# Pacing writes on the Pool queue around the scatter and gather DMAs of the expert layers, with a scratch tile for them

A Trainium2 kernel in raw Bass, reviewed for correctness before it was run.

## The reference

~~~python
import numpy as np
import jax
import jax.numpy as jnp
def _softmax(x, axis=-1):
    return jax.nn.softmax(x, axis=axis)
def _gelu(x):
    return jax.nn.gelu(x, approximate=True)
def _silu(x):
    return jax.nn.silu(x)
def _sigmoid(x):
    return jax.nn.sigmoid(x)
def _layernorm(x, axis=-1, eps=1e-05):
    m = jnp.mean(x, axis=axis, keepdims=True)
    v = jnp.var(x, axis=axis, keepdims=True)
    return (x - m) / jnp.sqrt(v + eps)
def _scatter_add(tgt, idx, src, axis=0):
    return tgt.at[idx].add(src)
def _segment_sum(src, seg, n):
    return jax.ops.segment_sum(src, seg, n)
kernel_name = 'mk_hybrid_d1_jaxref_r8_8c02e3'
def setup_inputs(seed: int=0):
    np.random.seed(seed)
    _w = jnp.asarray
    def _L0_attn_a_setup():
        import jax, jax.numpy as jnp
        import numpy as np
        DIM = 128
        HEADS = 16
        HEAD_DIM = DIM // HEADS
        ROPE_BASE = 500000.0
        SCALE = HEAD_DIM ** (-0.5)
        def _rope_cos_sin(T, dtype=jnp.float32):
            inv_freq = 1.0 / ROPE_BASE ** (jnp.arange(0, HEAD_DIM, 2, dtype=jnp.float32) / HEAD_DIM)
            t = jnp.arange(T, dtype=jnp.float32)
            freqs = t[:, None] * inv_freq[None, :]
            emb = jnp.concatenate([freqs, freqs], axis=-1)
            return (jnp.cos(emb).astype(dtype), jnp.sin(emb).astype(dtype))
        def _rotate_half(x):
            x1, x2 = jnp.split(x, 2, axis=-1)
            return jnp.concatenate([-x2, x1], axis=-1)
        def _apply_rope(x, cos, sin):
            return x * cos + _rotate_half(x) * sin
        key = jax.random.key(seed)
        k1, k2, k3 = jax.random.split(key, 3)
        B, T = (4, 512)
        x = jax.random.normal(k1, (B, T, DIM), dtype=jnp.float32)
        W_qkv = jax.random.normal(k2, (DIM, 3 * DIM), dtype=jnp.float32) * DIM ** (-0.5)
        W_out = jax.random.normal(k3, (DIM, DIM), dtype=jnp.float32) * DIM ** (-0.5)
        return {'x': x, 'W_qkv': W_qkv, 'W_out': W_out}
    _L0_attn_a_in = _L0_attn_a_setup()
    def _L0_attn_b_setup():
        import jax, jax.numpy as jnp
        import numpy as np
        D_MODEL = 128
        N_HEAD = 16
        HEAD_DIM = D_MODEL // N_HEAD
        EPS = 1e-06
        B, T = (4, 128)
        def _eml(x, agg, eps=EPS):
            return jnp.log(jnp.abs(x) + eps) - jnp.log(agg + eps)
        def _split_heads(t):
            b, s, _ = t.shape
            return t.reshape(b, s, N_HEAD, HEAD_DIM).transpose(0, 2, 1, 3)
        key = jax.random.key(seed)
        k0, k1, k2, k3 = jax.random.split(key, 4)
        x = jax.random.normal(k0, (B, T, D_MODEL), dtype=jnp.float32)
        bound = 0.1 / np.sqrt(D_MODEL)
        w_qkv = jax.random.uniform(k1, (3 * D_MODEL, D_MODEL), jnp.float32, -bound, bound)
        w_ky = jax.random.uniform(k2, (D_MODEL, D_MODEL), jnp.float32, -bound, bound)
        w_proj = jax.random.uniform(k3, (D_MODEL, D_MODEL), jnp.float32, -bound, bound)
        return {'x': x, 'w_qkv': w_qkv, 'w_ky': w_ky, 'w_proj': w_proj}
    _L0_attn_b_in = _L0_attn_b_setup()
    def _L0_ffn_setup():
        import jax, jax.numpy as jnp
        import numpy as np
        H = 128
        I = 256
        E = 8
        TOP_K = 2
        NUM_SHARED = 1
        key = jax.random.key(seed)
        ks = jax.random.split(key, 9)
        s = 0.02
        x = jax.random.normal(ks[0], (2, 256, H), dtype=jnp.float32)
        sg_w = jax.random.normal(ks[1], (I, H), dtype=jnp.float32) * s
        su_w = jax.random.normal(ks[2], (I, H), dtype=jnp.float32) * s
        sd_w = jax.random.normal(ks[3], (H, I), dtype=jnp.float32) * s
        router_w = jax.random.normal(ks[4], (E, H), dtype=jnp.float32) * s
        routing_bias = jnp.zeros((E,), dtype=jnp.float32)
        wg = jax.random.normal(ks[5], (E, I, H), dtype=jnp.float32) * s
        wu = jax.random.normal(ks[6], (E, I, H), dtype=jnp.float32) * s
        wd = jax.random.normal(ks[7], (E, H, I), dtype=jnp.float32) * s
        return {'x': x, 'sg_w': sg_w, 'su_w': su_w, 'sd_w': sd_w, 'router_w': router_w, 'routing_bias': routing_bias, 'wg': wg, 'wu': wu, 'wd': wd}
    _L0_ffn_in = _L0_ffn_setup()
    _d = {'L0_attn_a_x': _L0_attn_a_in['x'], 'L0_attn_a_W_qkv': _L0_attn_a_in['W_qkv'], 'L0_attn_a_W_out': _L0_attn_a_in['W_out'], 'L0_attn_b_w_qkv': _L0_attn_b_in['w_qkv'], 'L0_attn_b_w_ky': _L0_attn_b_in['w_ky'], 'L0_attn_b_w_proj': _L0_attn_b_in['w_proj'], 'L0_ffn_sg_w': _L0_ffn_in['sg_w'], 'L0_ffn_su_w': _L0_ffn_in['su_w'], 'L0_ffn_sd_w': _L0_ffn_in['sd_w'], 'L0_ffn_router_w': _L0_ffn_in['router_w'], 'L0_ffn_routing_bias': _L0_ffn_in['routing_bias'], 'L0_ffn_wg': _L0_ffn_in['wg'], 'L0_ffn_wu': _L0_ffn_in['wu'], 'L0_ffn_wd': _L0_ffn_in['wd']}
    _x0 = _d['L0_attn_a_x']
    _d['L0_attn_a_x'] = jax.random.normal(jax.random.fold_in(jax.random.key(seed), 1), (8, 512, 128), dtype=_x0.dtype)
    del _x0
    return _d
def reference(L0_attn_a_x, L0_attn_a_W_qkv, L0_attn_a_W_out, L0_attn_b_w_qkv, L0_attn_b_w_ky, L0_attn_b_w_proj, L0_ffn_sg_w, L0_ffn_su_w, L0_ffn_sd_w, L0_ffn_router_w, L0_ffn_routing_bias, L0_ffn_wg, L0_ffn_wu, L0_ffn_wd):
    def _L0_attn_a_ref(x, W_qkv, W_out):
        import jax, jax.numpy as jnp
        import numpy as np
        DIM = 128
        HEADS = 16
        HEAD_DIM = DIM // HEADS
        ROPE_BASE = 500000.0
        SCALE = HEAD_DIM ** (-0.5)
        def _rope_cos_sin(T, dtype=jnp.float32):
            inv_freq = 1.0 / ROPE_BASE ** (jnp.arange(0, HEAD_DIM, 2, dtype=jnp.float32) / HEAD_DIM)
            t = jnp.arange(T, dtype=jnp.float32)
            freqs = t[:, None] * inv_freq[None, :]
            emb = jnp.concatenate([freqs, freqs], axis=-1)
            return (jnp.cos(emb).astype(dtype), jnp.sin(emb).astype(dtype))
        def _rotate_half(x):
            x1, x2 = jnp.split(x, 2, axis=-1)
            return jnp.concatenate([-x2, x1], axis=-1)
        def _apply_rope(x, cos, sin):
            return x * cos + _rotate_half(x) * sin
        B, T, D = x.shape
        H, hd = (HEADS, HEAD_DIM)
        qkv = (x @ W_qkv).reshape(B, T, 3, H, hd).transpose(2, 0, 3, 1, 4)
        q, k, v = (qkv[0], qkv[1], qkv[2])
        cos, sin = _rope_cos_sin(T, q.dtype)
        q = _apply_rope(q, cos, sin)
        k = _apply_rope(k, cos, sin)
        q_feat = jax.nn.elu(q * SCALE) + 1.0
        k_feat = jax.nn.elu(k) + 1.0
        kv = jnp.einsum('bhtd,bhtv->bhdv', k_feat, v)
        k_sum = k_feat.sum(axis=2)
        denom = jnp.maximum(jnp.einsum('bhtd,bhd->bht', q_feat, k_sum), 1e-06)
        out = jnp.einsum('bhtd,bhdv->bhtv', q_feat, kv) / denom[..., None]
        out = out.transpose(0, 2, 1, 3).reshape(B, T, D)
        return out @ W_out
    def _L0_attn_b_ref(x, w_qkv, w_ky, w_proj):
        import jax, jax.numpy as jnp
        import numpy as np
        D_MODEL = 128
        N_HEAD = 16
        HEAD_DIM = D_MODEL // N_HEAD
        EPS = 1e-06
        B, T = (4, 128)
        def _eml(x, agg, eps=EPS):
            return jnp.log(jnp.abs(x) + eps) - jnp.log(agg + eps)
        def _split_heads(t):
            b, s, _ = t.shape
            return t.reshape(b, s, N_HEAD, HEAD_DIM).transpose(0, 2, 1, 3)
        b, t, _ = x.shape
        qkv = x @ w_qkv.T
        q, k, v = jnp.split(qkv, 3, axis=-1)
        q, k, v = (_split_heads(q), _split_heads(k), _split_heads(v))
        scale = 1.0 / np.sqrt(HEAD_DIM)
        L = jnp.einsum('bhqd,bhkd->bhqk', q, k) * scale
        mask = jnp.tril(jnp.ones((t, t), dtype=L.dtype))[None, None]
        k_y = _split_heads(x @ w_ky.T)
        L_y = jnp.einsum('bhqd,bhkd->bhqk', q, k_y) * scale
        agg = jnp.sum(jnp.exp(jnp.clip(L_y, -15.0, 15.0)) * mask, axis=-1, keepdims=True) + EPS
        r = _eml(L, agg)
        w = jax.nn.softplus(r) * mask
        A = w / (jnp.sum(w, axis=-1, keepdims=True) + EPS)
        out = jnp.einsum('bhqk,bhkd->bhqd', A, v)
        out = out.transpose(0, 2, 1, 3).reshape(b, t, D_MODEL)
        return out @ w_proj.T
    def _L0_ffn_ref(x, sg_w, su_w, sd_w, router_w, routing_bias, wg, wu, wd):
        import jax, jax.numpy as jnp
        import numpy as np
        H = 128
        I = 256
        E = 8
        TOP_K = 2
        NUM_SHARED = 1
        orig_shape = x.shape
        xt = x.reshape(-1, H)
        T = xt.shape[0]
        shared = jax.nn.silu(xt @ sg_w.T) * (xt @ su_w.T) @ sd_w.T
        shared = shared / NUM_SHARED
        logits = xt @ router_w.T + routing_bias
        probs = jax.nn.sigmoid(logits)
        topk_p, topk_idx = jax.lax.top_k(probs, TOP_K)
        topk_p = topk_p / jnp.sum(topk_p, axis=-1, keepdims=True)
        w = jnp.zeros((T, E), dtype=xt.dtype)
        w = w.at[jnp.arange(T)[:, None], topk_idx].add(topk_p)
        g = jnp.einsum('th,eih->tei', xt, wg)
        u = jnp.einsum('th,eih->tei', xt, wu)
        h = jax.nn.silu(g) * u
        y = jnp.einsum('tei,ehi->teh', h, wd)
        routed = jnp.einsum('te,teh->th', w, y)
        return (shared + routed).reshape(orig_shape)
    x = L0_attn_a_x
    x = x + _L0_attn_a_ref(_layernorm(x, axis=-1), L0_attn_a_W_qkv, L0_attn_a_W_out)
    x = x + _L0_ffn_ref(_layernorm(x, axis=-1), L0_ffn_sg_w, L0_ffn_su_w, L0_ffn_sd_w, L0_ffn_router_w, L0_ffn_routing_bias, L0_ffn_wg, L0_ffn_wu, L0_ffn_wd)
    x = x + _L0_attn_b_ref(_layernorm(x, axis=-1), L0_attn_b_w_qkv, L0_attn_b_w_ky, L0_attn_b_w_proj)
    x = x + _L0_ffn_ref(_layernorm(x, axis=-1), L0_ffn_sg_w, L0_ffn_su_w, L0_ffn_sd_w, L0_ffn_router_w, L0_ffn_routing_bias, L0_ffn_wg, L0_ffn_wu, L0_ffn_wd)
    return x
_drawn_inputs = setup_inputs
def setup_inputs(seed=0):
    import zlib
    import numpy as np
    out = dict(_drawn_inputs(seed))
    spreads = {'L0_ffn_routing_bias': (0.0, 0.8)}
    factors = {'L0_attn_b_w_qkv': 8.0,
     'L0_attn_b_w_ky': 8.0,
     'L0_attn_b_w_proj': 8.0,
     'L0_ffn_sg_w': 3.325,
     'L0_ffn_su_w': 3.231,
     'L0_ffn_sd_w': 3.201,
     'L0_ffn_router_w': 5.828,
     'L0_ffn_wg': 4.838,
     'L0_ffn_wu': 4.81,
     'L0_ffn_wd': 4.795}
    for name, (base, spread) in spreads.items():
        noise = np.random.default_rng([zlib.crc32(name.encode()), seed]).standard_normal(out[name].shape)
        drawn = base * np.exp(spread * noise) if base else spread * noise
        out[name] = jnp.asarray(drawn.astype(out[name].dtype))
    for name, factor in factors.items():
        out[name] = (out[name] * factor).astype(out[name].dtype)
    return out
~~~

## The kernel before

This version passed the check below.

Parts that the change does not touch are left out, as marked.

~~~python
from contextlib import ExitStack
import numpy as np
import concourse.bass as bass
from concourse import mybir
F32 = mybir.dt.float32
F32R = mybir.dt.float32r
I32 = mybir.dt.int32
ALU = mybir.AluOpType
ACT = mybir.ActivationFunctionType
AX = mybir.AxisListType
B, T, D = 8, 512, 128
H, HD = 16, 8
TT = T // 128
E, INNER = 9, 256
IC = INNER // 128
ROUTED = E - 1
SCALE = HD ** -0.5
LN_EPS = 1e-5
EPS = 1e-6
CLIP_LO, CLIP_HI = float(np.exp(np.float32(-15.0))), float(np.exp(np.float32(15.0)))
ROPE_BASE = 500000.0
GROUPS = H // 4
PARTS = 4
HALF = H // 2
OW = 32
SIZES_1, SIZES_2 = (3, 5), (6, 2)
MOST = TT * max(*SIZES_1, *SIZES_2)
def slots_of(batches):
    return (2 * batches * T + ROUTED * 127) // 128
SLOTS = slots_of(MOST // TT)
def shape_constants():
# ... lines 32 to 35 left out
    cos = np.tile(np.cos(emb), (1, H)).astype(np.float32)
    sin = np.tile(np.sin(emb) * sign, (1, H)).astype(np.float32)
# ... lines 38 to 46 left out
    tables["ones_s"] = np.tile((np.arange(OW)[None, :] // HD == np.arange(GROUPS)[:, None]).reshape(1, -1), (128, 1))
    tables["reaches"] = np.concatenate([np.triu(np.ones((128, 128))), np.ones((128, T - 128))], 1)
    tables["counts"] = np.tile(np.arange(1, T + 1), (128, 1))
    earlier = np.triu(np.ones((128, 128)), 1)
    tables["earlier"] = np.concatenate([earlier, np.ones((128, 128))], 1)
    tables["steps"] = np.tile(np.arange(MOST) * 128, (128, 1))
    tables["before"] = np.tile(np.tril(np.ones((ROUTED, ROUTED)), -1).reshape(1, -1), (128, 1))
    tables["slots"] = np.tile(np.arange(SLOTS), (128, 1))
    tables["choice_rank"] = np.tile(np.arange(ROUTED, 0, -1, dtype=np.float32), (128, 1))
    return {k: np.ascontiguousarray(v, dtype=np.float32).reshape(v.shape[0], -1) for k, v in tables.items()}
CONSTANTS = {"rope_q": 2 * T, "rope_k": 2 * TT * D, "identity": 128, "same_head": D, "head_mask": H,
# ... lines 58 to 60 left out
WEIGHTS = {"w_a": 6 * D, "b_q": D, "b_ky": D,
           "b_k": D, "b_v": D, "b_proj": D,
           "w_expert": E * 3 * INNER, "w_router": ROUTED, "router_bias": ROUTED}
def build(nc, x_in, ins, out):
    ctx = ExitStack()
    with ctx:
        def sb(name, shape, dtype=F32):
            return ctx.enter_context(nc.sbuf_tensor(name, shape, dtype))
        def sem(name):
            return ctx.enter_context(nc.semaphore(name))
        psum = ctx.enter_context(nc.psum_tensor("psum", [128, 8, 512], F32))
        def bank(n, width=512):
            return psum[:, n, 0:width]
        x_res = sb("x_res", [128, (B + 2) * TT * D])
        const = {k: sb(k, [128, w], F32R if k == "earlier" else F32) for k, w in CONSTANTS.items() if not k.startswith("rope")}
        w = {k: sb(k, [128, n]) for k, n in WEIGHTS.items()}
        ident = const["identity"]
        stats = sb("stats", [128, TT, 6])
        mean_var = sb("mean_var", [128, TT, 2])
        var_eps = sb("var_eps", [128, TT])
        neg_half = sb("neg_half", [128, TT])
        rstd = sb("rstd", [128, TT])
        x_hat = sb("x_hat", [128, TT, D])
        xT = sb("xT", [128, T])
        def xs(n, t=0, tiles=1):
            return x_res[:, bass.ds((n - 1) * (TT * D) + t * D, tiles * D)]
# ... lines 87 to 91 left out
        def start(eng, engine):
            for s, k in starts[engine]:
                eng.sem_inc(s, k)
        stacks = sb("stacks", [128, 4 * GROUPS * T], F32R)
        ring_a = sb("ring_a", [128, 12 * T])
        ring_b = sb("ring_b", [128, 12 * T])
        r_rows = sb("r_rows", [128, 8 * T])
        values = sb("values", [128, 2, TT, H, OW])
        eps_once, eps_twice = sb("eps_once", [128, 1]), sb("eps_twice", [128, 1])
        kv_bd = ring_b[:, 8 * T:8 * T + D + H]
        oT = sb("oT", [128, T])
        o_tok = sb("o_tok", [128, TT, D])
        den, rec = (ring_b[:, k * T:k * T + TT * H].rearrange("p (t h) -> p t h", t=TT) for k in (9, 10))
        def spare(width, counted=[8 * T]):
# ... lines 106 to 110 left out
        SETUP = 4
        first_loads = ["identity", "w_a", "rope_q", "rope_k", "same_head", "head_mask"]
        rest_loads = [k for k in [*const, *w] if k not in first_loads]
        class Norm:
# ... lines 115 to 132 left out
            def pool_rstd(self, p, n):
                p.wait_ge(self.var_ready, n + 1)
                nc.gpsimd.tensor_tensor(rstd[:], var_eps[:], neg_half[:], ALU.pow).then_inc(self.rstd_ready, 1)
            def vector_hat(self, v, n):
                v.wait_ge(self.rstd_ready, n + 1)
# ... lines 138 to 168 left out
        A_STEPS = range(1, B + 2)
        AHEAD = 2
# ... lines 171 to 274 left out
        def a_vector_step(v, b):
# ... lines 276 to 311 left out
            if b == 8:
                ffn_1.vector_stats(v, ffn_1.first_late)
        def attn_a_vector(v):
            a_stats(v, 1)
            na.vector_hat(v, 1)
            v.wait_ge(loaded_first, 16 * len(first_loads))
            a_rotate_q(v, 1)
            a_stats(v, 2)
            for b in A_STEPS:
                a_vector_step(v, b)
        def a_copy_output(a, b):
            a.wait_ge(a_oT, b)
            a.wait_ge(a_y, b - 1)
            nc.scalar.copy(oT[:], bank(7)).then_inc(a_oTc, 1)
        def a_exponential(a, b, n):
            a.wait_ge(a_min, 2 * b + n + 1)
            e = (q_exp, k_exp)[n]
            nc.scalar.activation(e, e, ACT.Exp).then_inc(a_exp, 1)
        def a_scalar_step(a, b):
            if b <= B:
                a.wait_ge(a_vm, b + 1)
                a.wait_ge(a_sum, b - 1)
                nc.scalar.copy(v_ones[:, b % 2, :, 0:D], tiles(bank(7))).then_inc(a_v, 1)
            if b < B:
                na.scalar_copy(a, b + 1, 7)
            if 1 <= b - AHEAD <= ffn_1.sizes[0]:
                ffn_1.scalar_hat(a, b - AHEAD)
            if b <= B:
                a_exponential(a, b, 1)
            if b == 6:
                ffn_1.scalar_exp(a, 0)
            if 1 <= b - AHEAD <= ffn_1.sizes[0]:
                ffn_1.scalar_parts(a, b - AHEAD)
            if b > 1:
                a_copy_output(a, b)
            if b < B:
                a_exponential(a, b + 1, 0)
        def attn_a_scalar(a):
            na.scalar_copy(a, 1, 7)
            a_exponential(a, 1, 0)
            for b in A_STEPS:
                a_scalar_step(a, b)
        def attn_a_pool(p):
            na.pool_rstd(p, 1)
            nc.gpsimd.memset(x_res[:, B * TT * D:], 0.0).then_inc(set_zero, 1)
            na.pool_rstd(p, 2)
            for b in range(1, B + 1):
                if b + 2 <= B:
                    na.pool_rstd(p, b + 2)
                if 1 <= b - AHEAD + 1 <= ffn_1.sizes[0]:
                    ffn_1.pool_rstd(p, b - AHEAD + 1)
                if b == 4:
                    p.wait_ge(loaded, 16 * len(rest_loads))
                    nc.gpsimd.tensor_copy(const["earlier"][:], earlier_room).then_inc(split_low, 1)
                if b in (5, 6):
                    g = b - 5
                    whole, high, low = w["w_expert"][:, g * INNER:(g + 1) * INNER], w_shared[:, g, 0, :], w_shared[:, g, 1, :]
                    nc.gpsimd.tensor_copy(high, whole).then_inc(split_high, 1)
                    p.wait_ge(split_high, g + 1)
                    nc.gpsimd.tensor_tensor(low, whole, high.bitcast(F32), ALU.subtract).then_inc(split_low, 1)
            ffn_1.send(p, 0)
        split_high, split_low, x_zeroed = sem("split_high"), sem("split_low"), sem("x_zeroed")
        x_sorted = [nc.dram_tensor(f"x_sorted{g}", (SLOTS * 128, D), F32, kind="Internal").ap() for g in range(2)]
        y_sorted = [nc.dram_tensor(f"y_sorted{g}", (SLOTS * 128, D), F32, kind="Internal").ap() for g in range(2)]
        w_shared = sb("w_shared", [128, 2, 2, INNER], F32R)
        x_rows = r_rows[:].rearrange("p (r t n) -> p r t n", r=B, t=TT)
        fetched = r_rows[:].rearrange("p (r a t n) -> p r a t n", r=4, a=2, t=TT)
        slot_rows = ring_a[:, 0:4 * T].rearrange("p (r s n) -> p r s n", r=4, s=4)
        x_turned = ring_a[:, 4 * T:6 * T].rearrange("p (r n) -> p r n", r=2)
        y_out = sb("y_out", [128, 2, 4, 128])
        silu_out = ring_b[:, 0:2 * T].rearrange("p (r n) -> p r n", r=2)
        hidden = ring_b[:, 4 * T:12 * T].rearrange("p (r n) -> p r n", r=8)
        hidden_turned = ring_b[:, 2 * T:4 * T].rearrange("p (r n) -> p r n", r=2)
        parts = sb("parts", [128, 2, 2, T], F32R)
        f_stats, f_mean_var = sb("f_stats", [128, TT, 6]), sb("f_mean_var", [128, TT, 2])
        f_var_eps, f_rstd, f_nbias, nbias = (sb(k, [128, TT]) for k in ("f_var_eps", "f_rstd", "f_nbias", "nbias"))
        chosen = sb("chosen", [128, MOST * ROUTED], F32R)
        rows_of = sb("rows_of", [128, 2, B * TT], I32)
        gate = sb("gate", [128, 2, B * TT])
        table = sb("table", [1, 2, SLOTS], I32)
        logit_room, route_room, best_room, choice_room = (spare(n * MOST) for n in (ROUTED, 4 * ROUTED, 6, 2 * ROUTED))
        above_room, place_room, row_f_room = (spare(n * MOST) for n in (ROUTED, ROUTED, 2))
        tile_count, tiles_before, tiles_to = (spare(ROUTED) for _ in range(3))
        before_part = spare(ROUTED * ROUTED).rearrange("p (a e) -> p a e", a=ROUTED)
        by_expert = lambda ap: ap.rearrange("p (t e) -> p t e", e=ROUTED)
        PRODUCTS = ((0, 0), (0, 1), (1, 0))
        CHOSEN, GATED, LINKS = 14, 18, 26
        TABLE_LINKS = 5
        SCALAR_LEAD = {1: -11, 2: -10, 4: -7, 6: -6, 8: -5, 10: -4, 11: -1}
        VECTOR_LEAD = {0: -12, 5: -3, 6: -6, 8: -5, 9: -2, 10: -4}
        TENSOR_LEAD = {3: -8, 5: -7, 7: -6, 9: -5}
        class NothingFollows:
            takes_rest = False
            def tensor_step(self, pe, n):
                pass
            def scalar_step(self, a, n):
                pass
            def vector_step(self, v, n):
                pass
            def pool_step(self, p, n):
                pass
        rows_back = [sem(f"rows_back{k}") for k in range(4)]
        x_loaded = [sem(f"x_loaded{k}") for k in range(4)]
        y_stored = [sem(f"y_stored{k}") for k in range(2)]
        class Experts:
            def __init__(self, name, previous, sizes, shared_first, shared_after, adds_after, led=False):
                self.previous, self.led, self.sizes = previous, led, sizes
                self.shared_first, self.shared_after, self.adds_after = shared_first, shared_after, adds_after
                self.following = NothingFollows()
                self.slots = [slots_of(s) for s in sizes]
                self.pairs = [(s + 1) // 2 for s in self.slots]
                self.quads = [(s + 3) // 4 for s in self.slots]
                self.all_pairs, self.all_quads = sum(self.pairs), sum(self.quads)
                self.first_late = sizes[0] + 1
                self.scored = B - self.first_late + 2
                (self.turned, self.logits, self.ranks, self.gate_up, self.quad_turned, self.h_turned, self.down,
                 self.shared_y) = (sem(f"{name}_{k}") for k in (
                     "turned", "logits", "ranks", "gate_up", "quad_turned", "h_turned", "down", "shared_y"))
                (self.hat, self.xT_ready, self.x_high, self.exp_ready, self.silu, self.quad_copied, self.h_copied,
                 self.quad_out) = (sem(f"{name}_{k}") for k in (
                     "hat", "xT_ready", "x_high", "exp_ready", "silu", "quad_copied", "h_copied", "quad_out"))
                (self.stats_done, self.mean_done, self.var_ready, self.bias_ready, self.x_low, self.logit_ready, self.chain,
                 self.table_link, self.hidden, self.shared_x, self.first_x, self.x) = (sem(f"{name}_{k}") for k in (
                     "stats_done", "mean_done", "var_ready", "bias_ready", "x_low", "logit_ready", "chain", "table_link", "hidden",
                     "shared_x", "first_x", "x"))
                self.rstd_ready, self.sent = sem(f"{name}_rstd_ready"), sem(f"{name}_sent")
                self.quads_earlier = previous.all_quads if led else 0
                self.batches_earlier = B if led else 0
                self.columns = {}
                self.items, self.down_bank, self.turn_bank_order = self.orders()
            def orders(self):
                items = [("shared", b, c) for b in self.shared_first for c in range(IC)]
                down = [("shared", b) for b in self.shared_first]
                turns = [("quad", 0)]
                for j in range(self.all_pairs):
                    items.append(("pair", j))
                    if j > 1 and j % 2 == 0:
                        down.append(("quad", j // 2 - 1))
                    if j % 2 == 0 and j // 2 + 1 < self.all_quads:
                        turns.append(("quad", j // 2 + 1))
                    for b in self.shared_after.get(j, ()):
                        items += [("shared", b, c) for c in range(IC)]
                        down.append(("shared", b))
                    if self.first_late <= self.batch_turned(j) <= B:
                        turns.append(("turn", self.batch_turned(j)))
                down.append(("quad", self.all_quads - 1))
                return items, down, turns
            def batch_turned(self, j):
                return j + self.first_late - 1
            def wait_batch(self, eng, b):
                eng.wait_ge(self.x, b)
            def group_of(self, b):
                return 0 if b <= self.sizes[0] else 1
            def first_of(self, g):
                return 1 + g * self.sizes[0]
            def is_early(self, b):
                return b <= self.sizes[0]
            def turn_room(self, b):
                return bank((0 if self.led else 4) if self.is_early(b) else 6)
            def route_bank(self, g):
                return 7 if g == 1 else 1 if self.led else 4
            def one_by_one(self, g):
                return g == 0 and not self.led
            def logit_count(self, g):
                return sum(self.sizes[0] if self.one_by_one(k) else 1 for k in range(g + 1))
            def logit_room_of(self, g, first, last):
                return psum[:, self.route_bank(g), first * ROUTED:last * ROUTED]
            def rank_room(self, g, first, last):
                return psum[:, self.route_bank(g), (MOST + first) * ROUTED:(MOST + last) * ROUTED]
            def tiles(self, g):
                return TT * self.sizes[g]
            def parts_of(self, b):
                at = 2 * T * (b - 1)
                if self.led and b in (5, 6):
                    return parts[:, b - 5]
                if self.led and b > 6:
                    at = 2 * T * (b - 3)
# ... lines 489 to 650 left out
            def tensor(self, pe):
# ... lines 652 to 654 left out
                for j in range(self.all_pairs):
# ... lines 656 to 664 left out
                    for b in self.shared_after.get(j, ()):
                        self.tensor_shared(pe, b)
                    if self.first_late <= j + self.first_late - 2 <= B:
                        self.tensor_logits(pe, j + self.first_late - 2)
                    if self.first_late <= self.batch_turned(j) <= B:
                        self.turn(pe, self.batch_turned(j))
                    if j - self.all_pairs + 12 in TENSOR_LEAD:
                        self.following.tensor_step(pe, TENSOR_LEAD[j - self.all_pairs + 12])
                self.pair_down(pe, self.all_pairs - 2)
                self.pair_turn(pe, self.all_pairs - 1)
# ... lines 675 to 695 left out
                    a.wait_ge(self.hidden, k - 1)
                nc.scalar.activation(silu_out[:, k % 2, :], bank(2 * (k % 2)), ACT.Silu).then_inc(self.silu, 1)
            def pair_silu(self, a, j):
                k, many = self.items.index(("pair", j)), len(self.pair_slots(j)[1])
                a.wait_ge(self.gate_up, k + 1)
                if k > 1:
                    a.wait_ge(self.hidden, k - 1)
                first = 2 * (k % 2)
                nc.scalar.activation(silu_out[:, k % 2, 0:many * INNER].rearrange("p (m n) -> p m n", m=many),
                                     psum[:, first:first + many, 0:INNER], ACT.Silu).then_inc(self.silu, 1)
            def pair_copy(self, a, j):
                width = len(self.pair_slots(j)[1]) * INNER
                a.wait_ge(self.h_turned, j + 1)
                if j > 1:
                    a.wait_ge(self.down, j - 1)
                nc.scalar.copy(hidden_turned[:, j % 2, 0:width], bank(5, width)).then_inc(self.h_copied, 1)
            def quad_copy(self, a, n):
                width = self.quad_slots(n)[2] * 128
                a.wait_ge(self.quad_turned, n + 1)
                if n > 1:
                    a.wait_ge(self.gate_up, self.last_pair_item(n - 2) + 1)
                nc.scalar.copy(x_turned[:, n % 2, 0:width], bank(6, width)).then_inc(self.quad_copied, 1)
            def quad_evict(self, a, n):
                many = self.quad_slots(n)[2]
                a.wait_ge(self.down, 2 * n + 2)
                if n > 1:
                    a.wait_ge(y_stored[n % 2], 16 * ((self.quads_earlier + n) // 2))
                nc.scalar.copy(y_out[:, n % 2, 0:many, :], tiles(bank(4))[:, 0:many, :]).then_inc(self.quad_out, 1)
            def quad_store(self, a, n):
                g, first, many = self.quad_slots(n)
                a.wait_ge(self.quad_out, n + 1)
                nc.scalar.dma_start(y_sorted[g][first * 128:(first + many) * 128, :].rearrange("(s p) d -> p s d", p=128),
                                    y_out[:, n % 2, 0:many, :]).then_inc(y_stored[n % 2], 16)
            def scalar_shared(self, a, b):
                self.shared_silu(a, b, 0)
                self.shared_silu(a, b, 1)
            def lead_scalar(self, a, k):
                last = self.sizes[0]
                if 1 <= k <= last:
                    self.scalar_hat(a, k)
                if 1 <= k - 1 <= last:
                    self.scalar_parts(a, k - 1)
                if k == last + 3:
                    self.scalar_exp(a, 0)
                if k - 17 in self.shared_first:
                    self.scalar_shared(a, k - 17)
            def scalar(self, a):
                self.quad_copy(a, 0)
                for j in range(self.all_pairs):
                    self.pair_silu(a, j)
                    if j > 0:
                        self.pair_copy(a, j - 1)
                    if j % 2 == 0 and j // 2 + 1 < self.all_quads:
                        self.quad_copy(a, j // 2 + 1)
                    if j % 2 == 1 and j > 2:
                        self.quad_evict(a, (j - 3) // 2)
                    if j % 2 == 0 and j > 3:
                        self.quad_store(a, (j - 4) // 2)
                    if j == self.scored + 1:
                        self.scalar_exp(a, 1)
                    for b in self.shared_after.get(j, ()):
                        self.scalar_shared(a, b)
                    if self.first_late + j <= B:
                        self.scalar_hat(a, self.first_late + j)
                    if self.first_late <= self.batch_turned(j) <= B:
                        self.scalar_parts(a, self.batch_turned(j))
                    if j - self.all_pairs + 12 in SCALAR_LEAD:
                        self.following.scalar_step(a, SCALAR_LEAD[j - self.all_pairs + 12])
                self.pair_copy(a, self.all_pairs - 1)
                self.quad_store(a, self.all_quads - 2)
                self.quad_evict(a, self.all_quads - 1)
                self.quad_store(a, self.all_quads - 1)
            def pool_rstd(self, p, b):
                p.wait_ge(self.var_ready, b)
                nc.gpsimd.tensor_tensor(f_rstd[:], f_var_eps[:], neg_half[:], ALU.pow).then_inc(self.rstd_ready, 1)
            def send_tiles(self, p, g, first, last):
                if first == 0:
                    p.wait_ge(self.chain, self.chain_at(g, LINKS))
                    p.wait_ge(x_zeroed, 16 * 2)
                gt, at = self.tiles(g), g * self.tiles(0)
                for k in range(first, min(last, 2 * gt)):
                    n, t = divmod(k, gt)
                    nc.gpsimd.indirect_dma_start(
                        out=x_sorted[g][0:self.slots[g] * 128, :], out_offset=bass.IndirectOffsetOnAxis(ap=rows_of[:, n, at + t:at + t + 1], axis=0),
                        in_=x_rows[:, (at + t) // TT, t % TT, :], in_offset=None).then_inc(self.sent, 16)
            def send(self, p, g):
                self.send_tiles(p, g, 0, 2 * self.tiles(g))
            def fetch_tile(self, p, b, n, t):
                at = (b - 1) * TT + t
                nc.gpsimd.indirect_dma_start(
                    out=fetched[:, b % 4, n, t, :], out_offset=None,
                    in_=y_sorted[self.group_of(b)][0:self.slots[self.group_of(b)] * 128, :],
                    in_offset=bass.IndirectOffsetOnAxis(ap=rows_of[:, n, at:at + 1], axis=0)
                    ).then_inc(rows_back[b % 4], 16)
            def wait_fetch(self, p, b):
                if b in (1, self.first_late):
                    quads = self.quads_earlier + (self.quads[0] if b == 1 else self.all_quads)
                    p.wait_ge(self.sent, 16 * 2 * TT * B)
                    for k in range(2):
                        p.wait_ge(y_stored[k], 16 * ((quads + 1 - k) // 2))
                if b > 4:
                    p.wait_ge(self.x, b - 4)
            def fetch(self, p, b):
                self.wait_fetch(p, b)
                for n in range(2):
                    for t in range(TT):
                        self.fetch_tile(p, b, n, t)
            def late_fetch(self, p, k):
                b, k = self.first_late + k // (2 * TT), k % (2 * TT)
                if b > B:
                    return
                if k == 0:
                    self.wait_fetch(p, b)
                self.fetch_tile(p, b, k // TT, k % TT)
            def lead_pool(self, p, k):
                last = self.sizes[0]
                if 1 <= k + 1 <= last:
                    self.pool_rstd(p, k + 1)
                if last + 7 <= k < 18:
                    self.send_tiles(p, 0, 3 * (k - last - 7), 3 * (k - last - 6))
            def pool(self, p):
                if self.led:
                    self.send_tiles(p, 0, 3 * (11 - self.sizes[0]), 2 * self.tiles(0))
                for b in range(self.first_late, B + 1):
                    self.pool_rstd(p, b)
                self.send(p, 1)
                for b in range(1, self.first_late):
                    self.fetch(p, b)
                if self.following.takes_rest:
                    p.wait_ge(a_sum, B + 1)
                    nc.gpsimd.memset(values[:], 0.0).then_inc(set_values, 1)
                    self.following.pool_step(p, -12)
                    self.following.pool_step(p, -2)
                else:
                    for b in range(self.first_late, B + 1):
                        self.fetch(p, b)
            def sync(self, sp):
                if not self.led:
                    sp.wait_ge(a_feat, 2 * (B + 1))
                for n in range(self.all_quads):
                    g, first, many = self.quad_slots(n)
                    if first == 0:
                        sp.wait_ge(self.sent, 16 * 2 * TT * (self.sizes[0], B)[g])
                    if n > 3:
                        sp.wait_ge(self.quad_turned, n - 3)
                    sp.dma_start(slot_rows[:, n % 4, 0:many, :],
                                 x_sorted[g][first * 128:(first + many) * 128, :].rearrange("(s p) d -> p s d", p=128)
                                 ).then_inc(x_loaded[n % 4], 16)
            def vector_stats(self, v, b):
                self.previous.wait_batch(v, b)
                for t in range(TT):
                    nc.vector.bn_stats(f_stats[:, t, :], xs(b, t)).then_inc(self.stats_done, 1)
                v.wait_ge(self.stats_done, TT * b)
                v.wait_ge(self.hat, TT * (b - 1))
                for t in range(TT):
                    nc.vector.bn_aggr(f_mean_var[:, t, :], f_stats[:, t, :]).then_inc(self.mean_done, 1)
                v.wait_ge(self.mean_done, TT * b)
                nc.vector.tensor_scalar(f_var_eps[:], f_mean_var[:, :, 1], LN_EPS, None, ALU.add).then_inc(self.var_ready, 1)
            def vector_bias(self, v, b):
                v.wait_ge(self.rstd_ready, b)
                nc.vector.scalar_tensor_tensor(f_nbias[:], f_mean_var[:, :, 0], -1.0, f_rstd[:], ALU.mult, ALU.mult
                                               ).then_inc(self.bias_ready, 1)
            def vector_low(self, v, b):
                v.wait_ge(self.x_high, b)
                part = self.parts_of(b)
                nc.vector.tensor_tensor(part[:, 1, :], self.turn_room(b), part[:, 0, :].bitcast(F32), ALU.subtract
                                        ).then_inc(self.x_low, 1)
            def rooms(self, g):
                gt = self.tiles(g)
                of = lambda room, n, k: room[:, n * MOST * k:n * MOST * k + gt * k]
                route = [by_expert(of(route_room, n, ROUTED)) for n in range(4)]
                choice = [by_expert(of(choice_room, n, ROUTED)) for n in range(2)]
                best = [of(best_room, n, 1) for n in range(6)]
                return route, choice, best
            def spread(self, g, ap):
                return ap.unsqueeze(2).broadcast_to([128, self.tiles(g), ROUTED])
            def repeated(self, g, ap):
                return ap.unsqueeze(1).broadcast_to([128, self.tiles(g), ROUTED])
            def add_bias(self, v, g, first, last):
                room = logit_room[:, first * ROUTED:last * ROUTED]
                nc.vector.tensor_tensor(by_expert(room), by_expert(self.logit_room_of(g, first, last)),
                                        w["router_bias"][:].unsqueeze(1).broadcast_to([128, last - first, ROUTED]), ALU.add
                                        ).then_inc(self.logit_ready, 1)
            def vector_logits(self, v, g):
                v.wait_ge(self.logits, (self.sizes[0], B)[g])
                v.wait_ge(self.exp_ready, g)
                self.add_bias(v, g, 0, self.tiles(g))
            def vector_logits_of(self, v, b):
                v.wait_ge(loaded, 16 * len(rest_loads))
                v.wait_ge(self.logits, b)
                self.add_bias(v, 0, (b - 1) * TT, b * TT)
            def vector_first(self, v, g):
                at = self.chain_at(g, 0)
# ... lines 889 to 1034 left out
            def vector(self, v):
                late = self.first_late
                if self.led:
                    self.vector_stats(v, late)
                for j in range(self.all_pairs):
                    if j == self.all_pairs - 12:
                        self.following.vector_step(v, -13)
                    if late + j <= B:
                        self.vector_bias(v, late + j)
# ... lines 1044 to 1063 left out
                    if j - self.all_pairs + 12 in VECTOR_LEAD:
                        self.following.vector_step(v, VECTOR_LEAD[j - self.all_pairs + 12])
                if not self.following.takes_rest:
                    for b in range(1, B + 1):
                        if not any(b in some for some in self.adds_after.values()):
                            self.add_routed(v, b)
        DUS, LAG = 10, 6
        HEADS_A, HEADS_B = ((0, 1), (2, 3)), ((2, 3), (0, 1))
        RING = 3
        STEPS_A = B * DUS
        PIECES = ([(0, 0, 0, 0, 512)], [(0, 1, 0, 128, 384), (0, 3, 384, 384, 128)],
# ... lines 1075 to 1085 left out
        r_buf, d_buf = x_res[:, B * T:(B + 1) * T], x_res[:, (B + 1) * T:(B + 2) * T]
        v_tok = sb("v_tok", [128, 2, TT, D])
        delta = sb("delta", [128, T])
        delta_v, delta_n = (y_out[:, k].rearrange("p s n -> p (s n)") for k in range(2))
        KINDS = ("q", "ky", "k", "qr")
        dram_stack = {name: [nc.dram_tensor(f"stack_{name}{k}", (4 * 128, T), F32, kind="Internal").ap() for k in range(3)]
                      for name in KINDS}
        SPLITS = []
# ... lines 1094 to 1096 left out
        SHARED_BANK = []
# ... lines 1098 to 1117 left out
        SCORE_BANKS = score_banks()
        class LogAttention:
            takes_rest = True
            def __init__(self, previous):
                self.previous, self.following = previous, None
                self.all_quads = previous.all_quads
                self.made, self.a_score, self.sums, self.b_score, self.weighted = (
# ... lines 1125 to 1261 left out
            def tensor_step(self, pe, n):
# ... lines 1263 to 1282 left out
                if 0 <= n - STEPS_A:
                    self.following.lead_tensor(pe, n - STEPS_A)
            def tensor(self, pe):
                for n in range(STEPS_A + 2 * DUS + 2):
# ... lines 1287 to 1341 left out
            def scalar_step(self, a_, n):
# ... lines 1343 to 1370 left out
                if 0 <= n - STEPS_A:
                    self.following.lead_scalar(a_, n - STEPS_A)
            def scalar(self, a_):
                nc.scalar.preload_act_table_set("natural_log_exp_and_others")
# ... lines 1375 to 1444 left out
            def vector_step(self, v, n):
# ... lines 1446 to 1473 left out
                if i == 9 and 0 <= a - 1 < B:
                    self.correct(v, a - 1)
                if i == 0 and self.previous.first_late <= self.previous.first_late - 1 + a <= B:
                    self.previous.add_routed(v, self.previous.first_late - 1 + a)
                if 0 <= n - STEPS_A:
                    self.following.lead_vector(v, n - STEPS_A)
            def vector(self, v):
                for n in range(STEPS_A + 2 * DUS + 3):
                    self.vector_step(v, n)
            def mask(self, p, room, i):
# ... lines 1484 to 1488 left out
                for part in parts_of:
                    ins = nc.gpsimd.affine_select(out=part, in_=part, pattern=[[0, part.ap[1][1]], [1, 128]],
                                                  compare_op=ALU.is_ge, fill=0.0, base=0, channel_multiplier=-1)
                return ins
            def pool_step(self, p, n):
                (a, i), m = divmod(n, DUS), n - DUS - LAG
                if i == 8 and 0 <= a + 2 < B:
                    p.wait_ge(self.var_ready, a + 3)
                    nc.gpsimd.tensor_tensor(rstd[:], var_eps[:], neg_half[:], ALU.pow).then_inc(self.rstd_ready, 1)
                if 0 <= m - 1 < STEPS_A:
                    p.wait_ge(self.ln, 2 * m)
# ... lines 1500 to 1505 left out
                if 0 <= n - STEPS_A:
                    self.following.lead_pool(p, n - STEPS_A)
            def pool(self, p):
                for n in range(STEPS_A + DUS + LAG + 2):
# ... lines 1510 to 1564 left out
        ffn_2 = Experts("f2", log_attn, SIZES_2, shared_first=(1, 2, 3),
                        shared_after={1: (4,), 3: (5,), 5: (6,), 7: (7,), 9: (8,)}, adds_after={33: (1,), 36: (2,), 38: (3,)},
                        led=True)
        ffn_1.following, log_attn.following = log_attn, ffn_2
        stored = sem("stored")
        block = ctx.enter_context(nc.Block())
        @block.sync
        def _(s):
# ... lines 1573 to 1598 left out
            s.wait_ge(stored, 16 * B)
        @block.gpsimd
        def _(p):
            start(p, "pool")
            nc.gpsimd.memset(neg_half[:], -0.5).then_inc(setup, 1)
            nc.gpsimd.memset(v_ones[:, :, :, D:D + 1], 1.0).then_inc(setup, 1)
            nc.gpsimd.memset(eps_once[:], EPS).then_inc(setup, 1)
            nc.gpsimd.memset(eps_twice[:], 2 * EPS).then_inc(setup, 1)
            p.wait_ge(setup, SETUP)
            attn_a_pool(p)
# ... lines 1609 to 1636 left out
def lay_out(inputs):
# ... lines 1638 to 1644 left out
    laid = {
# ... lines 1646 to 1656 left out
        "router_bias": np.tile(inputs["L0_ffn_routing_bias"], (128, 1)),
    }
    return {k: np.ascontiguousarray(v) for k, v in laid.items()}
def kernel(**inputs):
# ... lines 1661 to 1665 left out
    dram = {k: nc.dram_tensor(f"in_{k}", a.shape, mybir.dt.from_np(a.dtype), kind="ExternalInput").ap()
            for k, a in arrays.items()}
    out = nc.dram_tensor("out", (B * T, D), F32, kind="ExternalOutput").ap()
# ... lines 1669 to 1672 left out
~~~

## The change

The change spaces out the indirect DMAs that the Pool engine issues in the two expert layers. After each scatter in `send_tiles`, and after each gather in `fetch` that is not in the final tail, Pool zeroes a private scratch tile `pause_room`, so descriptor bursts are spread and other traffic can get between them. The last gathers of the second layer stay unpaced. No result should change.

~~~diff
--- before.py
+++ after.py
@@ -399,8 +399,9 @@
         TABLE_LINKS = 5
         SCALAR_LEAD = {1: -11, 2: -10, 4: -7, 6: -6, 8: -5, 10: -4, 11: -1}
         VECTOR_LEAD = {0: -12, 5: -3, 6: -6, 8: -5, 9: -2, 10: -4}
         TENSOR_LEAD = {3: -8, 5: -7, 7: -6, 9: -5}
+        pause_room = sb("pause_room", [128, T])
         class NothingFollows:
             takes_rest = False
             def tensor_step(self, pe, n):
                 pass
@@ -777,8 +778,9 @@
                     n, t = divmod(k, gt)
                     nc.gpsimd.indirect_dma_start(
                         out=x_sorted[g][0:self.slots[g] * 128, :], out_offset=bass.IndirectOffsetOnAxis(ap=rows_of[:, n, at + t:at + t + 1], axis=0),
                         in_=x_rows[:, (at + t) // TT, t % TT, :], in_offset=None).then_inc(self.sent, 16)
+                    nc.gpsimd.memset(pause_room[:], 0.0)
             def send(self, p, g):
                 self.send_tiles(p, g, 0, 2 * self.tiles(g))
             def fetch_tile(self, p, b, n, t):
                 at = (b - 1) * TT + t
@@ -799,8 +801,10 @@
                 self.wait_fetch(p, b)
                 for n in range(2):
                     for t in range(TT):
                         self.fetch_tile(p, b, n, t)
+                        if self.following.takes_rest or b < self.first_late:
+                            nc.gpsimd.memset(pause_room[:], 0.0)
             def late_fetch(self, p, k):
                 b, k = self.first_late + k // (2 * TT), k % (2 * TT)
                 if b > B:
                     return
~~~

## The check

The check is the build for the chip, then a run in the instruction-level simulator with its race detector on. The run must end, and the outputs must be finite and agree with the reference within bounds. The ways it can end:

A. it passes
B. a data race: two accesses to the same memory (SBUF, PSUM or DRAM) that nothing orders, a PSUM bank conflict among them
C. a semaphore race: a wait that different increments can meet, or an increment or clear that is not ordered with a wait and can change what the wait sees
D. deadlock or hang: instructions wait on each other for ever, whether the build finds the cycle, the simulator stops, or the run times out
E. NaN or inf turns up in an output or on the way
F. wrong values: finite, but they differ from the reference by more than the check allows
G. a read of memory that was never written or still holds another tile's data, or an access out of bounds
H. the build refuses the kernel: no space, an operand or instruction that the hardware rules do not allow, or a check of the builder such as low-precision accumulation
I. the chip stops the program with an error

## The review, before the run

**SBUF space.** `pause_room = sb("pause_room", [128, T])` takes 512 fp32, or 2048 bytes per partition, in a kernel that already shares most of its rooms.

- The visible allocations, in fp32 words, are: `x_res` 5120, listed constants about 1830, weights about 8336, norm tiles about 1070, `stacks` 8192, `ring_a` and `ring_b` 6144 each, `r_rows` 4096 and `values` 4096.
- The rest are `oT` and `o_tok` 1024, `w_shared` 1024, `y_out` 1024, `parts` 2048, routing tiles with `f_stats`, `f_mean_var` and the other small norm tiles about 480, `v_tok` 1024 and `delta` 512.
- That is about 52,160 words, or 208.7 kB. The Trainium skill's SBUF page gives about 208 KiB usable on trn2, which is 212,992 bytes.
- Roughly 4.3 kB is left before alignment and any tile in omitted lines, so 2 kB fits if the hidden tiles stay under about 2 kB.
- `v_ones` looks like a view of `values`, because the `values` memset waits `a_sum`. The routing rooms come from `spare`. Both suggest that the hidden code mostly makes views.

**`pause_room`, write after write.** Only Pool writes it and nobody reads it. Consecutive `nc.gpsimd.memset(pause_room[:], 0.0)` mostly have just an `indirect_dma_start` between them. No `then_inc` or `wait_ge` orders one memset after another.

- Layer 1 issues 64 sends and 24 fetches. Layer 2 issues 64 sends and 48 fetches. That makes 200 memsets, most in back-to-back runs.
- The Trainium skill's GPSIMD page says each core serves its own 16 partitions of every instruction and finishes its share before starting the next. The hazard it warns of is reading partitions that another core wrote.
- Every memset covers the same partitions with the same value, so the same core repeats each write in order and the chip's result cannot differ.
- The remaining question is whether the race detector accepts program order for two writes of one engine. The kernel waits on its own engine for read-after-write, for example `p.wait_ge(split_high, g + 1)`. The visible code has no same-engine overwrite without a wait to settle it.
- `mask` returns only its last `affine_select`, which suggests that completion in order on Pool is accepted. This is the place that deserves the least trust.

**Semaphore counts.** The memsets increment nothing, so all counts stand.

- Layer 1 sends 24 + 40 = 64 tiles.
- In layer 2 `lead_pool` sends 15 for k = 13 to 17, `pool` sends tiles 15 to 47 (33), and group 1 sends 16. That is 64 again.
- The wait `16 * 2 * TT * B` = 1024 is met by 64 × 16.
- `rows_back` still gets 8 × 16 per batch.

**Order of issue and deadlock.** A memset waits for nothing, so it can only delay Pool. Every Pool wait keeps its place in the queue, and no cycle is added. `send_tiles` is also reached through `lead_pool` between mask steps. There it costs time, while the masks keep their own semaphores.

**DMA sources in flight.** The scatter reads `x_rows` and `rows_of`, and the gather writes `fetched`. `pause_room` is a separate allocation and overlaps none of them. `wait_fetch` is unchanged, including `p.wait_ge(self.x, b - 4)`.

**Scope and condition.** `pause_room` is created in `build` before `Experts` is used, so the closure resolves. `self.following.takes_rest` exists on both `LogAttention` and `NothingFollows`. For layer 2, `b < self.first_late` means b ≤ 6. `late_fetch` calls `fetch_tile` directly and has no pause, which is harmless.

**Operand rules.** This is an fp32 memset on Pool into SBUF, the same form as the memset of `x_res`. It touches no PSUM.

**Shared SBUF port.** A Pool instruction can block, or be blocked by, a Vector instruction in a 2-port mode. The lock lasts one instruction, so the effect is timing only.

**Numerics and uninitialised data.** No value is read from the new tile and no arithmetic changes.

The capacity and race-rule suspicions cannot be closed fully from the visible lines. Capacity has positive margin by the count, and the repeated write is a same-engine, same-partition write that no one observes.

Chances: A 0.52, B 0.26, C 0.01, D 0.02, E 0.005, F 0.01, G 0.01, H 0.16, I 0.005.

Forecast: A

## The result

The version failed with a data race.

~~~text
RaceCondition: Single-core race (core 0)
WRITE(pause_room) without proper synchronization with prior op WRITE(pause_room) which is Pool instruction #28, but this WRITE is only synchronized with Pool instructions through #25.
Prior Instruction I-595 :  PL Memset out=[dt.float32@pause_room_set:[[512, 128], [1, 512]]] mode=Const constant=0 
Current Instruction I-599 :  PL Memset out=[dt.float32@pause_room_set:[[512, 128], [1, 512]]] mode=Const constant=0 
~~~

## The repair

A later version passed the same check. Against the failing version:

~~~diff
--- before.py
+++ after.py
@@ -394,19 +394,23 @@
         tile_count, tiles_before, tiles_to = (spare(ROUTED) for _ in range(3))
         before_part = spare(ROUTED * ROUTED).rearrange("p (a e) -> p a e", a=ROUTED)
         by_expert = lambda ap: ap.rearrange("p (t e) -> p t e", e=ROUTED)
         PRODUCTS = ((0, 0), (0, 1), (1, 0))
         CHOSEN, GATED, LINKS = 14, 18, 26
         TABLE_LINKS = 5
         SCALAR_LEAD = {1: -11, 2: -10, 4: -7, 6: -6, 8: -5, 10: -4, 11: -1}
         VECTOR_LEAD = {0: -12, 5: -3, 6: -6, 8: -5, 9: -2, 10: -4}
         TENSOR_LEAD = {3: -8, 5: -7, 7: -6, 9: -5}
-        pause_room = sb("pause_room", [128, T])
+        pause_room, paused, pauses = sb("pause_room", [128, T]), sem("paused"), [0]
+        def pause(p):
+            pauses[0] += 1
+            nc.gpsimd.memset(pause_room[:], 0.0).then_inc(paused, 1)
+            p.wait_ge(paused, pauses[0])
         class NothingFollows:
             takes_rest = False
             def tensor_step(self, pe, n):
                 pass
             def scalar_step(self, a, n):
                 pass
             def vector_step(self, v, n):
                 pass
             def pool_step(self, p, n):
@@ -773,19 +777,19 @@
                 if first == 0:
                     p.wait_ge(self.chain, self.chain_at(g, LINKS))
                     p.wait_ge(x_zeroed, 16 * 2)
                 gt, at = self.tiles(g), g * self.tiles(0)
                 for k in range(first, min(last, 2 * gt)):
                     n, t = divmod(k, gt)
                     nc.gpsimd.indirect_dma_start(
                         out=x_sorted[g][0:self.slots[g] * 128, :], out_offset=bass.IndirectOffsetOnAxis(ap=rows_of[:, n, at + t:at + t + 1], axis=0),
                         in_=x_rows[:, (at + t) // TT, t % TT, :], in_offset=None).then_inc(self.sent, 16)
-                    nc.gpsimd.memset(pause_room[:], 0.0)
+                    pause(p)
             def send(self, p, g):
                 self.send_tiles(p, g, 0, 2 * self.tiles(g))
             def fetch_tile(self, p, b, n, t):
                 at = (b - 1) * TT + t
                 nc.gpsimd.indirect_dma_start(
                     out=fetched[:, b % 4, n, t, :], out_offset=None,
                     in_=y_sorted[self.group_of(b)][0:self.slots[self.group_of(b)] * 128, :],
                     in_offset=bass.IndirectOffsetOnAxis(ap=rows_of[:, n, at:at + 1], axis=0)
                     ).then_inc(rows_back[b % 4], 16)
@@ -797,19 +801,19 @@
                         p.wait_ge(y_stored[k], 16 * ((quads + 1 - k) // 2))
                 if b > 4:
                     p.wait_ge(self.x, b - 4)
             def fetch(self, p, b):
                 self.wait_fetch(p, b)
                 for n in range(2):
                     for t in range(TT):
                         self.fetch_tile(p, b, n, t)
                         if self.following.takes_rest or b < self.first_late:
-                            nc.gpsimd.memset(pause_room[:], 0.0)
+                            pause(p)
             def late_fetch(self, p, k):
                 b, k = self.first_late + k // (2 * TT), k % (2 * TT)
                 if b > B:
                     return
                 if k == 0:
                     self.wait_fetch(p, b)
                 self.fetch_tile(p, b, k // TT, k % TT)
             def lead_pool(self, p, k):
                 last = self.sizes[0]
~~~

## Which parts matter

Each of these was run through the same check:

- only the part of the repair at lines 403 to 403 (from `pause_room = sb("pause_room", [128, T])`) of the failing version: failed with a data race, as before
- the repair without its part at lines 782 to 782 (from `nc.gpsimd.memset(pause_room[:], 0.0)`) of the failing version: failed with a data race, as before
- the repair without its part at lines 806 to 806 (from `nc.gpsimd.memset(pause_room[:], 0.0)`) of the failing version: failed with a data race, as before

## Why

**The fault.** The change puts a bare `nc.gpsimd.memset(pause_room[:], 0.0)` after each scatter in `send_tiles` and after most gathers in `fetch`. All of them write the whole of one tile, `pause_room`, and none carries a `then_inc`. With no increment of its own, no memset is counted directly by a `wait_ge`, and between the two reported writes no wait on Pool covers the earlier one.

The next memset follows on the same Pool queue with normally only an `indirect_dma_start` between. That DMA's `then_inc(self.sent, 16)` or `then_inc(rows_back[b % 4], 16)` counts the DMA's own completion and says nothing about the memset beside it. Issue order alone separates the two writes.

**The message.** Both instructions are `PL Memset` with the same output, `pause_room_set:[[512, 128], [1, 512]]`, which is all 128 partitions and all 512 fp32 columns. The later one is known to follow Pool instructions only "through #25", while the earlier write is #28. Some earlier wait on Pool had covered completions up to #25, and nothing after it covered #28. The detector therefore does not accept program order on Pool as order between two writes of the same bytes. By the printed code the two instructions belong to the first two loop trips of `send_tiles` in `ffn_1.send(p, 0)`.

**The repair.** The helper `pause(p)` attaches `.then_inc(paused, 1)` to the memset and follows it with `p.wait_ge(paused, pauses[0])`. The Python counter rises by one per emitted memset, and all of them are on one queue. The n-th wait is therefore met only when n memsets have finished. By the visible loops the total is 64 sends and 24 fetches in the first layer, then 64 sends and 48 fetches in the second, which is 200. Each memset is then complete before Pool goes on, so the next write is ordered after it.

This creates the missing order and does not merely hide it from the check. It also changes timing: Pool now stops until each memset has landed before issuing the next DMA.

**Which parts decide.** The definition at line 403 alone failed as before, since nothing called the helper. The repair without the change at line 782 failed, because the memsets in `send_tiles` stayed bare. The repair without the change at line 806 failed, because those in `fetch` stayed bare. Both call sites are therefore needed. The calls need the definition by name; calls without it were not run.

The condition `if self.following.takes_rest or b < self.first_late` and the size of `pause_room` are unchanged in the passing version, so neither had to change for the check to pass. The same holds for the SBUF space the tile takes.

**Not settled.** A cheaper cure may exist, such as one slice of the tile per memset, or an increment on each memset with the wait placed just before the next one. Neither was run. Whether the pauses give any speed is not shown.

## On a chip

Harm on a chip is unlikely: every memset writes the same zeros to the same partitions, nothing reads `pause_room`, and so the final bytes cannot depend on the order. This rests on the code. The Trainium skill's GPSIMD Engine Reference warns of a later Pool instruction reading partitions that a different core wrote, which does not happen here; no chip run is shown.

## The review in hindsight

The review found the right pair of writes, said "No `then_inc` or `wait_ge` orders one memset after another", named it the place of least trust and gave B 0.26. It still chose A.

The step that went wrong is "`mask` returns only its last `affine_select`, which suggests that completion in order on Pool is accepted." That concerns whether one increment on a last instruction may stand for earlier ones. Here there is no increment at all, so the example could not carry over. The visible loop also takes one `part` at a time, and the review did not check that any part is written twice.

The review also saw no same-engine overwrite without a wait in the visible code, but did not read that as evidence. The kernel before has visible repeated writes by one engine that are separated by waits. `vector_stats` rewrites `f_stats` for each batch only after `v.wait_ge(self.stats_done, TT * b)` has covered the batch before. `pool_rstd` rewrites `f_rstd` behind `p.wait_ge(self.var_ready, b)`. The new memset, unlike these, had neither an increment nor a wait.

Finally, "a same-engine, same-partition write that no one observes" argues about the result. The race detector asks whether something orders the accesses, whatever the values. The worry over SBUF space was unfounded: the tile kept its size in the passing version.

## What to carry to other kernels

When a change adds filler or scratch instructions on Pool to a hand-synchronised kernel, count each repeated write to the same bytes of the scratch tile as an access that needs order, even if nobody reads it and the value never changes. Being next in one engine's queue was not accepted as order between two Pool writes; an increment on the write and a wait on that count before the next write was. An increment on a neighbouring DMA counts that DMA, not the write. Fix every site that writes the tile, since either site left bare still failed.
